# Reordered and re-lagged pipeline stages in the gated edge phase, the GAT edge-message phase and dense2

A Trainium2 kernel in raw Bass, reviewed for correctness before it was run.

## The reference

~~~python
import numpy as np
import jax
import jax.numpy as jnp
def _softmax(x, axis=-1):
    return jax.nn.softmax(x, axis=axis)
def _gelu(x):
    return jax.nn.gelu(x, approximate=True)
def _silu(x):
    return jax.nn.silu(x)
def _sigmoid(x):
    return jax.nn.sigmoid(x)
def _layernorm(x, axis=-1, eps=1e-05):
    m = jnp.mean(x, axis=axis, keepdims=True)
    v = jnp.var(x, axis=axis, keepdims=True)
    return (x - m) / jnp.sqrt(v + eps)
def _scatter_add(tgt, idx, src, axis=0):
    return tgt.at[idx].add(src)
def _segment_sum(src, seg, n):
    return jax.ops.segment_sum(src, seg, n)
kernel_name = 'mk_gnn_resnorm_d4_gnn_r64_22c685'
def setup_inputs(seed: int=0):
    np.random.seed(seed)
    _w = jnp.asarray
    def _rec_inputs():
        import jax
        import jax.numpy as jnp
        _gk = jax.random.key(seed)
        x = -0.000202 + 1 * jax.random.normal(jax.random.fold_in(_gk, 1), (50000, 128), jnp.float32)
        src = jax.random.randint(jax.random.fold_in(_gk, 2), (25000,), 0, 50000, jnp.int32)
        dst = jnp.minimum((50000 * jax.random.uniform(jax.random.fold_in(_gk, 3), (25000,)) ** 2.0).astype(jnp.int32), 49999)
        _o = jnp.argsort(dst, stable=True)
        src = src[_o]
        dst = dst[_o]
        return (x, src, dst)
    x, src, dst = _rec_inputs()
    def _L0_gnn_setup():
        import jax, jax.numpy as jnp
        import numpy as np
        N_NODES = 50000
        N_EDGES = 12500
        DIM = 128
        BN_EPS = 1e-05
        key = jax.random.key(seed)
        ks = jax.random.split(key, 12)
        d = DIM
        s = 1.0 / np.sqrt(d)
        x = jax.random.normal(ks[0], (N_NODES, d), dtype=jnp.float32)
        edge_index = jax.random.randint(ks[1], (2, N_EDGES), 0, N_NODES, dtype=jnp.int64)
        W_msg = jax.random.uniform(ks[2], (d, d), jnp.float32, -s, s)
        b_msg = jax.random.uniform(ks[3], (d,), jnp.float32, -s, s)
        sa = 1.0 / np.sqrt(2 * d)
        W_att = jax.random.uniform(ks[4], (2 * d, 1), jnp.float32, -sa, sa)
        b_att = jax.random.uniform(ks[5], (1,), jnp.float32, -sa, sa)
        W_ih = jax.random.uniform(ks[6], (3 * d, d), jnp.float32, -s, s)
        b_ih = jax.random.uniform(ks[7], (3 * d,), jnp.float32, -s, s)
        W_hh = jax.random.uniform(ks[8], (3 * d, d), jnp.float32, -s, s)
        b_hh = jax.random.uniform(ks[9], (3 * d,), jnp.float32, -s, s)
        gamma = jnp.ones((d,), jnp.float32)
        beta = jnp.zeros((d,), jnp.float32)
        return {'x': x, 'edge_index': edge_index, 'W_msg': W_msg, 'b_msg': b_msg, 'W_att': W_att, 'b_att': b_att, 'W_ih': W_ih, 'b_ih': b_ih, 'W_hh': W_hh, 'b_hh': b_hh, 'gamma': gamma, 'beta': beta}
    _L0_gnn_all = _L0_gnn_setup()
    _L0_gnn_in = {k: v for k, v in _L0_gnn_all.items() if k in ('W_msg', 'b_msg', 'W_att', 'b_att', 'W_ih', 'b_ih', 'W_hh', 'b_hh', 'gamma', 'beta')}
    del _L0_gnn_all
    def _L1_gnn_setup():
        import jax, jax.numpy as jnp
        import numpy as np
        N_NODES = 100000
        N_EDGES = 10000
        IN_DIM = 128
        OUT_DIM = 128
        key = jax.random.key(seed)
        k1, k2, k3, k4 = jax.random.split(key, 4)
        x = jax.random.normal(k1, (N_NODES, IN_DIM), dtype=jnp.float32)
        edge_index = jax.random.randint(k2, (2, N_EDGES), 0, N_NODES, dtype=jnp.int64)
        bound = 1.0 / np.sqrt(IN_DIM)
        W = jax.random.uniform(k3, (OUT_DIM, IN_DIM), minval=-bound, maxval=bound, dtype=jnp.float32)
        b = jax.random.uniform(k4, (OUT_DIM,), minval=-bound, maxval=bound, dtype=jnp.float32)
        return {'x': x, 'edge_index': edge_index, 'W': W, 'b': b}
    _L1_gnn_all = _L1_gnn_setup()
    _L1_gnn_in = {k: v for k, v in _L1_gnn_all.items() if k in ('W', 'b')}
    del _L1_gnn_all
    def _L2_gnn_setup():
        import jax, jax.numpy as jnp
        import numpy as np
        N_NODES = 50000
        N_EDGES = 9375
        IN_DIM = 128
        OUT_DIM = 128
        EPS = 1e-05
        def _layernorm(x, gamma, beta):
            mu = jnp.mean(x, axis=-1, keepdims=True)
            var = jnp.mean(jnp.square(x - mu), axis=-1, keepdims=True)
            return (x - mu) * jax.lax.rsqrt(var + EPS) * gamma + beta
        key = jax.random.key(seed)
        k1, k2, k3 = jax.random.split(key, 3)
        h = jax.random.normal(k1, (N_NODES, IN_DIM), dtype=jnp.float32)
        edge_index = jax.random.randint(k2, (2, N_EDGES), 0, N_NODES, dtype=jnp.int64)
        ln_gamma = jnp.ones((IN_DIM,), dtype=jnp.float32)
        ln_beta = jnp.zeros((IN_DIM,), dtype=jnp.float32)
        W = jax.random.normal(k3, (OUT_DIM, 2 * IN_DIM), dtype=jnp.float32) * (1.0 / np.sqrt(2 * IN_DIM))
        b = jnp.zeros((OUT_DIM,), dtype=jnp.float32)
        return {'h': h, 'edge_index': edge_index, 'ln_gamma': ln_gamma, 'ln_beta': ln_beta, 'W': W, 'b': b}
    _L2_gnn_all = _L2_gnn_setup()
    _L2_gnn_in = {k: v for k, v in _L2_gnn_all.items() if k in ('ln_gamma', 'ln_beta', 'W', 'b')}
    del _L2_gnn_all
    def _L3_gnn_setup():
        import jax, jax.numpy as jnp
        import numpy as np
        N = 50000
        E = 6250
        D_IN = 128
        H = 4
        C = 64
        HC = H * C
        H3 = 6
        D_OUT = 128
        def _gat(x, src, dst, W, a_src, a_dst, b, concat):
            n = x.shape[0]
            h_, c_ = a_src.shape
            h = (x @ W).reshape(n, h_, c_)
            e = (h * a_src).sum(-1)[src] + (h * a_dst).sum(-1)[dst]
            e = jnp.where(e > 0, e, 0.2 * e)
            m = jax.ops.segment_max(e, dst, num_segments=n)
            w = jnp.exp(e - m[dst])
            denom = jax.ops.segment_sum(w, dst, num_segments=n)
            alpha = w / (denom[dst] + 1e-16)
            out = jax.ops.segment_sum(h[src] * alpha[:, :, None], dst, num_segments=n)
            out = out.reshape(n, h_ * c_) if concat else out.mean(axis=1)
            return out + b
        key = jax.random.key(seed)
        ks = jax.random.split(key, 22)
        rn = lambda k, shape, s=0.05: jax.random.normal(k, shape, dtype=jnp.float32) * s
        return {'x': rn(ks[0], (N, D_IN), 1.0), 'edge_index': jax.random.randint(ks[1], (2, E), 0, N, dtype=jnp.int32), 'W1': rn(ks[2], (D_IN, HC)), 'as1': rn(ks[3], (H, C)), 'ad1': rn(ks[4], (H, C)), 'b1': jnp.zeros((HC,), jnp.float32), 's1W': rn(ks[5], (D_IN, HC)), 's1b': jnp.zeros((HC,), jnp.float32), 'W2': rn(ks[6], (HC, HC)), 'as2': rn(ks[7], (H, C)), 'ad2': rn(ks[8], (H, C)), 'b2': jnp.zeros((HC,), jnp.float32), 's2W': rn(ks[9], (HC, HC)), 's2b': jnp.zeros((HC,), jnp.float32), 'W3': rn(ks[10], (HC, H3 * D_OUT)), 'as3': rn(ks[11], (H3, D_OUT)), 'ad3': rn(ks[12], (H3, D_OUT)), 'b3': jnp.zeros((D_OUT,), jnp.float32), 's3W': rn(ks[13], (HC, D_OUT)), 's3b': jnp.zeros((D_OUT,), jnp.float32)}
    _L3_gnn_all = _L3_gnn_setup()
    _L3_gnn_in = {k: v for k, v in _L3_gnn_all.items() if k in ('W1', 'as1', 'ad1', 'b1', 's1W', 's1b', 'W2', 'as2', 'ad2', 'b2', 's2W', 's2b', 'W3', 'as3', 'ad3', 'b3', 's3W', 's3b')}
    del _L3_gnn_all
    return {'x': x, 'src': src, 'dst': dst, 'L0_gnn_W_msg': _L0_gnn_in['W_msg'], 'L0_gnn_b_msg': _L0_gnn_in['b_msg'], 'L0_gnn_W_att': _L0_gnn_in['W_att'], 'L0_gnn_b_att': _L0_gnn_in['b_att'], 'L0_gnn_W_ih': _L0_gnn_in['W_ih'], 'L0_gnn_b_ih': _L0_gnn_in['b_ih'], 'L0_gnn_W_hh': _L0_gnn_in['W_hh'], 'L0_gnn_b_hh': _L0_gnn_in['b_hh'], 'L0_gnn_gamma': _L0_gnn_in['gamma'], 'L0_gnn_beta': _L0_gnn_in['beta'], 'L1_gnn_W': _L1_gnn_in['W'], 'L1_gnn_b': _L1_gnn_in['b'], 'L2_gnn_ln_gamma': _L2_gnn_in['ln_gamma'], 'L2_gnn_ln_beta': _L2_gnn_in['ln_beta'], 'L2_gnn_W': _L2_gnn_in['W'], 'L2_gnn_b': _L2_gnn_in['b'], 'L3_gnn_W1': _L3_gnn_in['W1'], 'L3_gnn_as1': _L3_gnn_in['as1'], 'L3_gnn_ad1': _L3_gnn_in['ad1'], 'L3_gnn_b1': _L3_gnn_in['b1'], 'L3_gnn_s1W': _L3_gnn_in['s1W'], 'L3_gnn_s1b': _L3_gnn_in['s1b'], 'L3_gnn_W2': _L3_gnn_in['W2'], 'L3_gnn_as2': _L3_gnn_in['as2'], 'L3_gnn_ad2': _L3_gnn_in['ad2'], 'L3_gnn_b2': _L3_gnn_in['b2'], 'L3_gnn_s2W': _L3_gnn_in['s2W'], 'L3_gnn_s2b': _L3_gnn_in['s2b'], 'L3_gnn_W3': _L3_gnn_in['W3'], 'L3_gnn_as3': _L3_gnn_in['as3'], 'L3_gnn_ad3': _L3_gnn_in['ad3'], 'L3_gnn_b3': _L3_gnn_in['b3'], 'L3_gnn_s3W': _L3_gnn_in['s3W'], 'L3_gnn_s3b': _L3_gnn_in['s3b']}
def reference(x, src, dst, L0_gnn_W_msg, L0_gnn_b_msg, L0_gnn_W_att, L0_gnn_b_att, L0_gnn_W_ih, L0_gnn_b_ih, L0_gnn_W_hh, L0_gnn_b_hh, L0_gnn_gamma, L0_gnn_beta, L1_gnn_W, L1_gnn_b, L2_gnn_ln_gamma, L2_gnn_ln_beta, L2_gnn_W, L2_gnn_b, L3_gnn_W1, L3_gnn_as1, L3_gnn_ad1, L3_gnn_b1, L3_gnn_s1W, L3_gnn_s1b, L3_gnn_W2, L3_gnn_as2, L3_gnn_ad2, L3_gnn_b2, L3_gnn_s2W, L3_gnn_s2b, L3_gnn_W3, L3_gnn_as3, L3_gnn_ad3, L3_gnn_b3, L3_gnn_s3W, L3_gnn_s3b):
    import jax
    import jax.numpy as jnp
    def _L0_gnn_ref(x, edge_index, W_msg, b_msg, W_att, b_att, W_ih, b_ih, W_hh, b_hh, gamma, beta):
        import jax, jax.numpy as jnp
        import numpy as np
        N_NODES = 50000
        N_EDGES = 12500
        DIM = 128
        BN_EPS = 1e-05
        num_nodes, d = x.shape
        src = edge_index[0]
        dst = edge_index[1]
        xs = x[src]
        xd = x[dst]
        att = jax.nn.sigmoid(xs @ W_att[:d] + xd @ W_att[d:] + b_att)
        messages = (xs @ W_msg + b_msg) * att
        aggregated = jax.ops.segment_sum(messages, dst, num_segments=num_nodes)
        gi = aggregated @ W_ih.T + b_ih
        gh = x @ W_hh.T + b_hh
        i_r, i_z, i_n = jnp.split(gi, 3, axis=1)
        h_r, h_z, h_n = jnp.split(gh, 3, axis=1)
        r = jax.nn.sigmoid(i_r + h_r)
        z = jax.nn.sigmoid(i_z + h_z)
        n = jnp.tanh(i_n + r * h_n)
        h_new = (1.0 - z) * n + z * x
        mean = jnp.mean(h_new, axis=0)
        var = jnp.var(h_new, axis=0)
        return gamma * (h_new - mean) * jax.lax.rsqrt(var + BN_EPS) + beta
    def _L1_gnn_ref(x, edge_index, W, b):
        import jax, jax.numpy as jnp
        import numpy as np
        N_NODES = 100000
        N_EDGES = 10000
        IN_DIM = 128
        OUT_DIM = 128
        src = edge_index[0]
        dst = edge_index[1]
        messages = x[src]
        agg = jax.ops.segment_sum(messages, dst, num_segments=x.shape[0])
        out = jax.nn.relu(agg @ W.T + b)
        return out
    def _L2_gnn_ref(h, edge_index, ln_gamma, ln_beta, W, b):
        import jax, jax.numpy as jnp
        import numpy as np
        N_NODES = 50000
        N_EDGES = 9375
        IN_DIM = 128
        OUT_DIM = 128
        EPS = 1e-05
        def _layernorm(x, gamma, beta):
            mu = jnp.mean(x, axis=-1, keepdims=True)
            var = jnp.mean(jnp.square(x - mu), axis=-1, keepdims=True)
            return (x - mu) * jax.lax.rsqrt(var + EPS) * gamma + beta
        src, dst = (edge_index[0], edge_index[1])
        n = h.shape[0]
        hn = _layernorm(h, ln_gamma, ln_beta)
        ones = jnp.ones((src.shape[0],), dtype=h.dtype)
        deg_out = jnp.clip(jax.ops.segment_sum(ones, src, num_segments=n), 1.0)
        deg_in = jnp.clip(jax.ops.segment_sum(ones, dst, num_segments=n), 1.0)
        inv_sqrt_out = jax.lax.rsqrt(deg_out)
        inv_sqrt_in = jax.lax.rsqrt(deg_in)
        msg_src = hn * inv_sqrt_out[:, None]
        gathered = msg_src[src]
        agg = jax.ops.segment_sum(gathered, dst, num_segments=n)
        message = agg * inv_sqrt_in[:, None]
        cat = jnp.concatenate([hn, message], axis=1)
        return cat @ W.T + b
    def _L3_gnn_ref(x, edge_index, W1, as1, ad1, b1, s1W, s1b, W2, as2, ad2, b2, s2W, s2b, W3, as3, ad3, b3, s3W, s3b):
        import jax, jax.numpy as jnp
        import numpy as np
        N = 50000
        E = 6250
        D_IN = 128
        H = 4
        C = 64
        HC = H * C
        H3 = 6
        D_OUT = 128
        def _gat(x, src, dst, W, a_src, a_dst, b, concat):
            n = x.shape[0]
            h_, c_ = a_src.shape
            h = (x @ W).reshape(n, h_, c_)
            e = (h * a_src).sum(-1)[src] + (h * a_dst).sum(-1)[dst]
            e = jnp.where(e > 0, e, 0.2 * e)
            m = jax.ops.segment_max(e, dst, num_segments=n)
            w = jnp.exp(e - m[dst])
            denom = jax.ops.segment_sum(w, dst, num_segments=n)
            alpha = w / (denom[dst] + 1e-16)
            out = jax.ops.segment_sum(h[src] * alpha[:, :, None], dst, num_segments=n)
            out = out.reshape(n, h_ * c_) if concat else out.mean(axis=1)
            return out + b
        n = x.shape[0]
        loops = jnp.arange(n, dtype=edge_index.dtype)
        src = jnp.concatenate([edge_index[0], loops])
        dst = jnp.concatenate([edge_index[1], loops])
        h = jax.nn.elu(_gat(x, src, dst, W1, as1, ad1, b1, True) + x @ s1W + s1b)
        h = jax.nn.elu(_gat(h, src, dst, W2, as2, ad2, b2, True) + h @ s2W + s2b)
        h = jax.nn.elu(_gat(h, src, dst, W3, as3, ad3, b3, False) + h @ s3W + s3b)
        return h
    edge_index = jnp.stack([src, dst])
    x = _layernorm(x + _L0_gnn_ref(x, edge_index, L0_gnn_W_msg, L0_gnn_b_msg, L0_gnn_W_att, L0_gnn_b_att, L0_gnn_W_ih, L0_gnn_b_ih, L0_gnn_W_hh, L0_gnn_b_hh, L0_gnn_gamma, L0_gnn_beta), axis=-1)
    x = _layernorm(x + _L1_gnn_ref(x, edge_index, L1_gnn_W, L1_gnn_b), axis=-1)
    x = _layernorm(x + _L2_gnn_ref(x, edge_index, L2_gnn_ln_gamma, L2_gnn_ln_beta, L2_gnn_W, L2_gnn_b), axis=-1)
    x = _layernorm(x + _L3_gnn_ref(x, edge_index, L3_gnn_W1, L3_gnn_as1, L3_gnn_ad1, L3_gnn_b1, L3_gnn_s1W, L3_gnn_s1b, L3_gnn_W2, L3_gnn_as2, L3_gnn_ad2, L3_gnn_b2, L3_gnn_s2W, L3_gnn_s2b, L3_gnn_W3, L3_gnn_as3, L3_gnn_ad3, L3_gnn_b3, L3_gnn_s3W, L3_gnn_s3b), axis=-1)
    return x
_drawn_inputs = setup_inputs
def setup_inputs(seed=0):
    import zlib
    import numpy as np
    out = dict(_drawn_inputs(seed))
    spreads = {'L0_gnn_gamma': (1.0, 0.2),
     'L0_gnn_beta': (0.0, 0.1),
     'L2_gnn_ln_gamma': (1.0, 0.2),
     'L2_gnn_ln_beta': (0.0, 0.1),
     'L2_gnn_b': (0.0, 0.1),
     'L3_gnn_b1': (0.0, 0.1),
     'L3_gnn_s1b': (0.0, 0.1),
     'L3_gnn_b2': (0.0, 0.1),
     'L3_gnn_s2b': (0.0, 0.1),
     'L3_gnn_b3': (0.0, 0.1),
     'L3_gnn_s3b': (0.0, 0.1)}
    factors = {'L0_gnn_b_msg': 8.0,
     'L0_gnn_W_att': 4.359,
     'L0_gnn_b_ih': 5.658,
     'L0_gnn_b_hh': 6.341,
     'L3_gnn_as1': 4.303,
     'L3_gnn_ad1': 23.086,
     'L3_gnn_as2': 6.794,
     'L3_gnn_ad2': 75.513,
     'L3_gnn_as3': 8.0,
     'L3_gnn_ad3': 200.0}
    for name, (base, spread) in spreads.items():
        noise = np.random.default_rng([zlib.crc32(name.encode()), seed]).standard_normal(out[name].shape)
        drawn = base * np.exp(spread * noise) if base else spread * noise
        out[name] = jnp.asarray(drawn.astype(out[name].dtype))
    for name, factor in factors.items():
        out[name] = (out[name] * factor).astype(out[name].dtype)
    return out
~~~

## The kernel before

This version passed the check below.

Parts that the change does not touch are left out, as marked.

~~~python
from contextlib import ExitStack, contextmanager
import numpy as np
import concourse.bass as bass
from concourse import mybir
P = 128
N = 50000
E = 25000
D = 128
PER = 4
GROUP = P * PER
GROUPS = -(-N // GROUP)
NPAD = GROUPS * GROUP
LAST_VALID = (N - (GROUPS - 1) * GROUP) // PER
T = 196
EPAD = P * T
RING = 4
ITERS = T // RING
NROW = NPAD + RING * P
RG = RING
H1, C1 = 4, 64
HC = H1 * C1
H3 = 6
HELD = 84
EPS = 1e-5
BIG = 1e30
# ... lines 26 to 28 left out
ALU = mybir.AluOpType
ACT = mybir.ActivationFunctionType
AX = mybir.AxisListType
# ... lines 32 to 56 left out
def build(nc, A, out):
    ctx = ExitStack()
    with ctx:
        def sb(name, shape, dt=F32):
            return ctx.enter_context(nc.sbuf_tensor(name, shape, dt))
        def sem(name):
            return ctx.enter_context(nc.semaphore(name))
        def dram(name, shape):
            return nc.dram_tensor(name, shape, F32).ap()
        K = {"x": A["x"], "dma_sem": sem}
# ... lines 67 to 125 left out
        for n, (h, kb, w) in enumerate(((H1, 1, K["g1w"]), (H1, 2, K["g2w"]), (H3, 2, K["g3w"]))):
            table = (K["x3"], K["h4"], K["h5"])[n]
            pre, held = K[f"pre{n + 3}"], (T, HELD, HELD)[n]
            with (nc.sbuf_tensor(f"alpha{n}", [P, h, T], F32) as alpha,
                  nc.sbuf_tensor(f"hold{n}", [D, held, kb, P], F32) as hold):
# ... lines 131 to 136 left out
ZERO_PARTS = 12
ZC = NROW * D // P // ZERO_PARTS
# ... lines 139 to 142 left out
def prepare(nc, A, K):
    with phase(nc) as (ctx, sems):
        def sb(name, shape, dt=F32):
            return ctx.enter_context(nc.sbuf_tensor("prep_" + name, shape, dt))
        def sem(name):
            s = ctx.enter_context(nc.semaphore("prep_" + name))
# ... lines 149 to 171 left out
        pfirst = ctx.enter_context(nc.psum_tensor("prep_pfirst", [P, 512], F32))
        plast = ctx.enter_context(nc.psum_tensor("prep_plast", [P, 512], F32))
        ptot = ctx.enter_context(nc.psum_tensor("prep_ptot", [P, 2, 512], F32))
# ... lines 175 to 358 left out
def edges(nc, K, tag, table, weight, target):
    gated = tag == "e0"
    X = D if gated else 0
    W = D + 1 if gated else D
    with phase(nc) as (ctx, sems):
        def sb(name, shape, dt=F32):
            return ctx.enter_context(nc.sbuf_tensor(f"{tag}_{name}", shape, dt))
        def sem(name):
            s = ctx.enter_context(nc.semaphore(f"{tag}_{name}"))
# ... lines 368 to 376 left out
        psT = ctx.enter_context(nc.psum_tensor(f"{tag}_psT", [P, 2, 512], F32))
        psY = ctx.enter_context(nc.psum_tensor(f"{tag}_psY", [P, RING, 512], F32))
        psF = ctx.enter_context(nc.psum_tensor(f"{tag}_psF", [P, 512], F32))
# ... lines 380 to 390 left out
        if gated:
            HI = GROUPS * PER
# ... lines 393 to 398 left out
            count = ctx.enter_context(nc.psum_tensor("e0_count", [P, 512], F32))
            s_zero, s_zst, s_iota, s_deg, s_root = sem("zero"), sem("zst"), sem("iota"), sem("deg"), sem("root")
        with nc.Block() as block:
# ... lines 402 to 410 left out
            def _(pool):
                def fetch(i, k):
                    pool.wait_ge(s_slot, i * RING + (k + 1))
                    pool.sem_inc(s_go, 1)
                    if gated:
                        gather(pool, xs[:, k, 0:X], table, slot[:, k, 1:2]).then_inc(s_got[k], 16)
                    gather(pool, xs[:, k, X:X + D], table, slot[:, k, 0:1]).then_inc(s_got[k], 16)
                def put(i, k):
# ... lines 419 to 421 left out
                    scatter_add(pool, target, out_slot[:, k, :], res[:, k, :]).then_inc(s_put[k], 16)
                if gated:
                    pool.iota(iotaI[:, :], pattern=[[1, HI]], base=0, channel_multiplier=0).then_inc(s_iota, 1)
                for k in range(RING):
# ... lines 426 to 433 left out
            def _(v):
                step = Steps(v, s_v)
                def dot(i, k):
                    v.wait_ge(s_got[k], tile_count * i + tile_count)
                    v.tensor_tensor_reduce(junk[:, k, :], xs[:, k, 0:2 * D], K["att"][:, :], 1.0, 0.0, ALU.mult, ALU.add,
                                           logit[:, k:k + 1]).then_inc(s_logit, 1)
                def walk(i, k):
                    message = m[:, k, :] if gated else xs[:, k, :]
                    if gated:
                        v.wait_ge(s_att, upto(i, k))
                        step(v.tensor_scalar(message, xs[:, k, X:X + W], att[:, k:k + 1], None, ALU.mult))
                        v.wait_ge(s_res, upto(i, k, RING))
                    else:
                        v.wait_ge(s_got[k], tile_count * i + tile_count)
                    v.wait_ge(s_turn, upto(i, k, RING))
                    v.wait_ge(s_walk, upto(i, k, 1))
                    v.scalar_tensor_tensor(acc[:, k, :], acc[:, (k - 1) % RING, :], K["cont"][:, bass.ds(i * RING + k, 1)],
                                           message, ALU.mult, ALU.add).then_inc(s_walk, 1)
                    v.tensor_copy(slot[:, k, :], next_index(K, i, k)).then_inc(s_slot, 1)
                def result(i, k):
                    v.wait_ge(s_mm, upto(i, k))
                    v.wait_ge(s_put[k], 16 * i + 16)
                    v.scalar_tensor_tensor(res[:, k, :], K["bmsg"][:, :], acc[:, k, D:W], psY[:, k, 0:D],
                                           ALU.mult, ALU.add).then_inc(s_res, 1)
                v.tensor_copy(slot[:, :, :], K["edge_idx"][:, 0:RING, :]).then_inc(s_slot, RING)
                def codes(i, k):
                    t = bass.ds(i * RING + k, 1)
                    v.wait_ge(s_counted, upto(i, k, RING))
                    v.tensor_scalar(oh_lo[:, k, :], iota[:, 0:P], lo[:, t], None, ALU.is_equal)
                    v.tensor_scalar(oh_hi[:, k, :], iota[:, :], hi[:, t], None, ALU.is_equal).then_inc(s_code, 1)
                if gated:
                    v.memset(xs[:, :, X + D:X + W], 1.0)
                    v.memset(zero_row[:, :], 0.0)
                    prime(v, s_code)
                    src = K["edge_idx"][:, 0:T, 0]
                    v.tensor_scalar(loI[:, :], src, 2, P - 1, ALU.logical_shift_right, ALU.bitwise_and)
                    v.tensor_scalar(hiI[:, :], src, 9, 2, ALU.logical_shift_right, ALU.logical_shift_left)
                    step(v.tensor_scalar(lowI[:, :], src, 3, None, ALU.bitwise_and))
                    v.tensor_copy(lo[:, :], loI[:, :])
                    v.tensor_tensor(hi[:, :], hiI[:, :], lowI[:, :], ALU.add)
                    v.wait_ge(s_iota, 1)
                    step(v.tensor_copy(iota[:, :], iotaI[:, :]))
                    v.memset(zero[:, :], 0.0).then_inc(s_zero, 1)
                step(v.memset(acc[:, RING - 1, :], 0.0))
                prime(v, s_walk)
                turns(v, T, RING, [(dot, 0), (walk, 1), (codes, 0), (result, 3)] if gated else [(walk, 0)], step, int(gated))
                if gated:
                    v.wait_ge(s_counted, T + RING)
                    v.tensor_scalar(deg[:, :], count[:, 0:HI], 1.0, None, ALU.max).then_inc(s_deg, 1)
                    v.wait_ge(s_root, 1)
                    v.reciprocal(K["isq_out"][:, :], deg[:, :])
                v.wait_ge(s_finp, 1)
                v.tensor_copy(fin[:, :], psF[:, 0:D]).then_inc(s_fin, 1)
            @block.tensor
            def _(pe):
                def turn(i, k):
                    pe.wait_ge(s_walk, upto(i, k))
                    pe.wait_ge(s_evac, upto(i, k, 2))
                    pe.transpose(psT[:, k % 2, 0:P], acc[:, k, 0:D], K["ident"][:, :]).then_inc(s_turn, 1)
                def product(i, k):
                    pe.wait_ge(s_evac, upto(i, k))
                    pe.wait_ge(s_res, upto(i, k, RING))
# ... lines 496 to 500 left out
                prime(pe, s_turn, s_mm)
                if gated:
                    prime(pe, s_counted)
                    pe.wait_ge(s_zero, 1)
                    pe.matmul(count[:, 0:HI], zero_row[:, 0:P], zero_row[:, :], start=True, stop=False, skip_group_check=True)
                turns(pe, T, RING, [(turn, 0), (product, 1)] + ([(tally, 0)] if gated else []))
                pe.wait_ge(s_res, T + RING)
                pe.matmul(psF[:, 0:D], K["LL"][:, :], res[:, RING - 1, :], start=True, stop=True).then_inc(s_finp, 1)
            @block.scalar
            def _(act):
                def gate(i, k):
                    act.wait_ge(s_logit, i * RING + (k + 1))
                    act.activation(att[:, k:k + 1], logit[:, k:k + 1], ACT.Sigmoid, bias=K["batt"][:, 0:1]).then_inc(s_att, 1)
                def take(i, k):
                    act.wait_ge(s_turn, upto(i, k))
                    act.wait_ge(s_mm, upto(i, k, RING))
                    act.copy(accT[:, k, :], psT[:, k % 2, 0:P]).then_inc(s_evac, 1)
                    act.wait_ge(s_put[k], 16 * i + 16)
                    act.copy(out_slot[:, k, :], K["scat_idx"][:, bass.ds(i * RING + k, 1)]).then_inc(s_oslot, 1)
                def result(i, k):
                    act.wait_ge(s_mm, upto(i, k))
                    act.wait_ge(s_put[k], 16 * i + 16)
                    if tag == "e1":
                        act.copy(res[:, k, :], psY[:, k, 0:D]).then_inc(s_res, 1)
                    else:
                        act.activation(res[:, k, :], psY[:, k, 0:D], ACT.Copy,
                                       scale=K["isq_in"][:, bass.ds(i * RING + k, 1)]).then_inc(s_res, 1)
                prime(act, s_evac, s_res, s_att)
                turns(act, T, RING, [(gate, 0), (take, 2)] if gated else [(take, 0), (result, 2)])
                if gated:
                    act.wait_ge(s_deg, 1)
                    act.activation(deg[:, :], deg[:, :], ACT.Sqrt).then_inc(s_root, 1)
def gru(nc, A, K):
    with phase(nc) as (ctx, sems):
        def sb(name, shape, dt=F32):
            return ctx.enter_context(nc.sbuf_tensor("gru_" + name, shape, dt))
        def ps(name, ring=1):
            return ctx.enter_context(nc.psum_tensor("gru_" + name, [P, ring, GROUP], F32))
        def sem(name):
            s = ctx.enter_context(nc.semaphore("gru_" + name))
            sems.append(s)
            return s
        x, agg = sb("x", [P, RG, PER, D]), sb("agg", [P, RG, PER, D])
        xT, aT = sb("xT", [D, RG, GROUP]), sb("aT", [D, RG, GROUP])
# ... lines 545 to 550 left out
        s_st = [sem(f"st{b}") for b in range(RG)]
        s_turn = sem("turn")
        s_xT, s_aT = sem("xT"), sem("aT")
        s_mr, s_mz, s_mi = sem("mr"), sem("mz"), sem("mi")
# ... lines 555 to 559 left out
        with nc.Block() as block:
            xg, ag = grouped(A["x"]), grouped(K["agg0"])
            hg = K["hT"].rearrange("d (g n) -> g d n", g=GROUPS)
            @block.sync
            def _(sp):
                def load(i, b):
                    sp.wait_ge(s_turn, upto(i, b, RG))
                    sp.dma_start(flat(x[:, b]), xg[RG * i + b]).then_inc(s_ld[b], 16)
                    sp.dma_start(flat(agg[:, b]), ag[RG * i + b]).then_inc(s_ld[b], 16)
                def store(i, b):
                    sp.wait_ge(s_h, upto(i, b))
# ... lines 571 to 576 left out
            def _(pe):
                def turn(i, b):
                    pe.wait_ge(s_ld[b], 32 * i + 32)
                    pe.wait_ge(s_xT, upto(i, b, 2))
# ... lines 581 to 584 left out
                    last.then_inc(s_turn, 1)
                def product(i, b):
                    pe.wait_ge(s_xT, upto(i, b))
                    pe.wait_ge(s_aT, upto(i, b))
# ... lines 589 to 599 left out
            def _(act):
                def take(i, b):
                    act.wait_ge(s_turn, upto(i, b))
                    act.wait_ge(s_h, upto(i, b, RG))
# ... lines 604 to 618 left out
            def _(v):
# ... lines 620 to 625 left out
                def state(i, b):
# ... lines 627 to 631 left out
                    v.tensor_tensor(h[:, b, :], r[:, b, :], n[:, b, :], ALU.add).then_inc(s_h, 1)
                def stats(i, b):
                    v.wait_ge(s_h, upto(i, b))
                    v.bn_stats(K["stats"][:, g_slot(i, b), :].rearrange("p a b -> p (a b)"), h[:, b, :])
# ... lines 636 to 639 left out
                step(v.bn_stats(K["stats"][:, GROUPS - 1, :], valid))
                v.bn_aggr(mv[:, :], K["stats"][:, :, :].rearrange("p a b -> p (a b)")).then_inc(s_var, 1)
                v.wait_ge(s_sd, 1)
                step(v.reciprocal(sd[:, 1:2], sd[:, 0:1]))
# ... lines 644 to 648 left out
class Norm:
    def __init__(self, sb, sem, tag):
# ... lines 651 to 653 left out
        self.s_gate = sem(tag + "gate")
    def stats(self, v, step, b, u):
        for j in range(PER):
            last = v.bn_stats(self.st[:, b, j, :], u[:, j, :])
# ... lines 658 to 683 left out
    def rows_vector(self, v, step, i, b, out, u):
# ... lines 685 to 689 left out
        return last
def last_half(i, k):
    return half_upto(i, k, 1)
def stored(sp, s_st):
    for b in range(RG):
        sp.wait_ge(s_st[b], 16 * (len(range(b, GROUPS, RG)) + 1))
def stream(sp, s_ld, s_used, loads, stores):
# ... lines 697 to 709 left out
    for _, _, _, s_st, _ in stores:
        stored(sp, s_st)
def flat(ap):
    return ap.rearrange("p j d -> p (j d)")
def rows_of(ap, n=PER):
    return ap.unsqueeze(1).to_broadcast([P, n, ap.shape[1]])
def norm0(nc, A, K):
    with phase(nc) as (ctx, sems):
        def sb(name, shape, dt=F32):
            return ctx.enter_context(nc.sbuf_tensor("n0_" + name, shape, dt))
        def sem(name):
            s = ctx.enter_context(nc.semaphore("n0_" + name))
# ... lines 722 to 725 left out
        pb = ctx.enter_context(nc.psum_tensor("n0_pb", [P, 2, PER, D], F32))
# ... lines 727 to 733 left out
        with nc.Block() as block:
# ... lines 735 to 759 left out
            def _(pe):
                def turn(i, b):
                    pe.wait_ge(s_bT, upto(i, b))
                    pe.wait_ge(s_sum, upto(i, b, 2))
# ... lines 764 to 780 left out
def dense1(nc, K):
    with phase(nc) as (ctx, sems):
        def sb(name, shape, dt=F32):
            return ctx.enter_context(nc.sbuf_tensor("d1_" + name, shape, dt))
        def sem(name):
            s = ctx.enter_context(nc.semaphore("d1_" + name))
# ... lines 787 to 790 left out
        pT = ctx.enter_context(nc.psum_tensor("d1_pT", [P, 2, GROUP], F32))
        pP = ctx.enter_context(nc.psum_tensor("d1_pP", [P, 2, GROUP], F32))
# ... lines 793 to 802 left out
        with nc.Block() as block:
# ... lines 804 to 811 left out
            def _(v):
# ... lines 813 to 824 left out
                def total2(i, b):
                    v.wait_ge(s_mm, upto(i, b))
                    v.wait_ge(s_stp[b], 16 * i + 16)
                    v.tensor_tensor(flat(pre[:, b]), pP[:, b % 2, :], flat(x2[:, b]), ALU.add).then_inc(s_done, 1)
                prime(v, s_used, s_done, na.s_mv, nb.s_mv, nb.s_rs)
                turns(v, GROUPS, RG, [(total, 0), (first, 1), (lambda i, b: nb.inverse(v, step, i, b), 2), (total2, 4)], step, 5)
# ... lines 831 to 846 left out
            def _(pe):
                def turn(i, b):
                    pe.wait_ge(s_hn, upto(i, b))
                    pe.wait_ge(s_hT, upto(i, b, 2))
                    for j in range(PER):
                        last = pe.transpose(pT[:, b % 2, j * P:(j + 1) * P], hn[:, b, j, :], K["ident"][:, :])
                    last.then_inc(s_turn, 1)
                def product(i, b):
                    pe.wait_ge(s_hT, upto(i, b))
                    pe.wait_ge(s_done, upto(i, b, 2))
# ... lines 857 to 862 left out
                prime(pe, s_turn, s_mm)
                turns(pe, GROUPS, RG, [(product, 1), (turn, 0)])
            @block.scalar
            def _(act):
                def take(i, b):
                    act.wait_ge(s_turn, upto(i, b))
                    act.wait_ge(s_mm, upto(i, b, RG))
# ... lines 870 to 880 left out
                prime(act, s_hT, s_w, s_msg, na.s_sd, nb.s_sd)
                turns(act, GROUPS, RG, [(take, 4), (messages, 4), (lambda i, b: na.root(act, K, i, b), 0),
                                        (lambda i, b: nb.root(act, K, i, b), 1), (rows, 2)])
def dense2(nc, K):
    W = HC + 2 * H1
    W3 = D + 2 * H1
    with phase(nc) as (ctx, sems):
        def sb(name, shape, dt=F32):
            return ctx.enter_context(nc.sbuf_tensor("d2_" + name, shape, dt))
        def sem(name):
            s = ctx.enter_context(nc.semaphore("d2_" + name))
            sems.append(s)
            return s
        u, xT = sb("u", [P, RG, PER, D]), sb("xT", [D, RG, GROUP])
        x3 = sb("x3", [P, RG, PER, W3])
        pre = sb("pre", [P, RG, PER, HC])
        pT = ctx.enter_context(nc.psum_tensor("d2_pT", [P, 2, GROUP], F32))
        pP = ctx.enter_context(nc.psum_tensor("d2_pP", [P, PER, 512], F32))
        norm = Norm(sb, sem, "")
        s_ld = [sem(f"ld{b}") for b in range(RG)]
        s_stx, s_stp = ([sem(f"st{c}{b}") for b in range(RG)] for c in "xp")
        s_x3 = sem("x3")
        s_turn, s_xT = sem("turn"), sem("xT")
        s_mm, s_half = sem("mm"), sem("half")
        s_v, s_g = sem("v"), sem("g")
        with nc.Block() as block:
            pg, xg, og = (grouped(K[t]) for t in ("pre2", "x3", "pre3"))
            @block.sync
            def _(sp):
                stream(sp, s_ld, s_x3,
                       [lambda g, b: sp.dma_start(flat(u[:, b]), pg[g])],
                       [(5, s_half, last_half, s_stx, lambda g, b: sp.dma_start(xg[g], flat(x3[:, b]))),
                        (5, s_half, last_half, s_stp, lambda g, b: sp.dma_start(og[g], flat(pre[:, b])))])
            @block.vector
            def _(v):
                step = Steps(v, s_v)
                def stats(i, b):
                    v.wait_ge(s_ld[b], 16 * i + 16)
                    norm.stats(v, step, b, u[:, b])
                def product(i, b):
                    v.wait_ge(s_stp[b], 16 * i + 16)
                    for half in range(2):
                        v.wait_ge(s_mm, half_upto(i, b, half))
                        js = slice(half * PER // 2, (half + 1) * PER // 2)
                        v.tensor_copy(x3[:, b, js, D:W3], pP[:, js, HC:W])
                        v.tensor_tensor(pre[:, b, js], pP[:, js, 0:HC], rows_of(K["g1b"][:, :], PER // 2), ALU.add).then_inc(s_half, 1)
                prime(v, norm.s_mv)
                v.sem_inc(s_half, 2 * RG)
                turns(v, GROUPS, RG, [(stats, 0), (product, 4)], step, 1)
            @block.gpsimd
            def _(g):
                step = Steps(g, s_g)
                prime(g, norm.s_rs)
                turns(g, GROUPS, RG, [(lambda i, b: norm.scale_shift(g, K, step, i, b), 0)], step, 2)
            @block.tensor
            def _(pe):
                def turn(i, b):
                    pe.wait_ge(s_x3, upto(i, b))
                    pe.wait_ge(s_xT, upto(i, b, 2))
                    for j in range(PER):
                        last = pe.transpose(pT[:, b % 2, j * P:(j + 1) * P], x3[:, b, j, 0:D], K["ident"][:, :])
                    last.then_inc(s_turn, 1)
                def product(i, b):
                    pe.wait_ge(s_xT, upto(i, b))
                    for half in range(2):
                        pe.wait_ge(s_half, half_upto(i, b, half, 1))
                        for j in range(half * PER // 2, (half + 1) * PER // 2):
                            last = pe.matmul(pP[:, j, 0:W], xT[:, b, j * P:(j + 1) * P], K["g1d"][:, :], start=True, stop=True)
                        last.then_inc(s_mm, 1)
                prime(pe, s_turn)
                pe.sem_inc(s_mm, 2 * RG)
                turns(pe, GROUPS, RG, [(turn, 0), (product, 1)])
            @block.scalar
            def _(act):
                def take(i, b):
                    act.wait_ge(s_turn, upto(i, b))
                    act.wait_ge(s_half, half_upto(i, b, 1, RG))
                    act.copy(xT[:, b, :], pT[:, b % 2, :]).then_inc(s_xT, 1)
                def rows(i, b):
                    act.wait_ge(s_stx[b], 16 * i + 16)
                    act.wait_ge(s_turn, upto(i, b, RG))
                    norm.rows_scalar(act, i, b, x3[:, b, :, 0:D], u[:, b]).then_inc(s_x3, 1)
                prime(act, s_xT, s_x3)
                turns(act, GROUPS, RG, [(rows, 1), (take, 2)])
def edge_scores(nc, K, n, H, KB, table, alpha, hold, held):
    R = KB * D
    with phase(nc) as (ctx, sems):
        def sb(name, shape, dt=F32):
            return ctx.enter_context(nc.sbuf_tensor(f"es{n}_{name}", shape, dt))
        def sem(name):
            s = ctx.enter_context(nc.semaphore(f"es{n}_{name}"))
# ... lines 972 to 982 left out
        pb = ctx.enter_context(nc.psum_tensor(f"es{n}_pb", [P, 2 * H, P], F32))
        pt = ctx.enter_context(nc.psum_tensor(f"es{n}_pt", [P, 2, 512], F32))
        psT = ctx.enter_context(nc.psum_tensor(f"es{n}_psT", [P, 2, 512], F32))
        s_got = [K["dma_sem"](f"es{n}_got{k}") for k in range(RING)]
        s_slot, s_v, s_go, s_bc, s_pb, s_ends, s_pt = (sem("slot"), sem("v"), sem("go"), sem("bc"), sem("pb"),
                                                       sem("ends"), sem("pt"))
        s_diff, s_turn, s_evac = sem("diff"), sem("turn"), sem("evac")
        s_arg, s_exp = sem("arg"), sem("exp")
        with nc.Block() as block:
# ... lines 992 to 1000 left out
            def _(v):
                def scores(i, k):
                    v.wait_ge(s_got[k], 32 * i + 32)
                    v.tensor_copy(rows[:, bass.ds(i * RING + k, 1), :, :].rearrange("p t s h -> p (t s) h"), got[:, k, :, R:])
                    v.tensor_copy(slot[:, k, :], next_index(K, i, k)).then_inc(s_slot, 1)
                def difference(i, k):
                    v.wait_ge(s_got[k], 32 * i + 32)
                    v.wait_ge(s_turn, upto(i, k, RING))
# ... lines 1009 to 1064 left out
            def _(pe):
                def turn(i, k):
                    pe.wait_ge(s_diff, i * RING + (k + 1))
                    pe.wait_ge(s_evac, upto(i, k, 2))
# ... lines 1069 to 1084 left out
            def _(act):
                def take(i, k):
                    act.wait_ge(s_turn, upto(i, k))
                    act.copy(hold[:, bass.ds(i * RING + k, 1)].rearrange("d t a b -> d (t a b)"),
# ... lines 1089 to 1094 left out
def edge_messages(nc, K, n, H, KB, weight, table, target, alpha, hold, held):
    C = C1 if n < 2 else D
    W = H * C
    O = W if n < 2 else D
    with phase(nc) as (ctx, sems):
        def sb(name, shape, dt=F32):
            return ctx.enter_context(nc.sbuf_tensor(f"em{n}_{name}", shape, dt))
        def sem(name):
            s = ctx.enter_context(nc.semaphore(f"em{n}_{name}"))
# ... lines 1104 to 1107 left out
        R = KB * D
# ... lines 1109 to 1114 left out
        psT = ctx.enter_context(nc.psum_tensor(f"em{n}_psT", [P, 2, 512], F32))
        psY = ctx.enter_context(nc.psum_tensor(f"em{n}_psY", [P, 2, 512 * (-(-W // 512))], F32))
        psF = ctx.enter_context(nc.psum_tensor(f"em{n}_psF", [P, 512], F32))
# ... lines 1118 to 1120 left out
        s_diff = sem("diff")
        s_turn = sem("turn")
        s_evac = sem("evac")
        s_mm = sem("mm")
        s_walk = sem("walk")
        s_oslot, s_v = sem("oslot"), sem("v")
        s_fin, s_finp = sem("fin"), sem("finp")
        s_finput = K["dma_sem"](f"em{n}_finput")
        s_y = sem("y")
        s_heads = sem("heads")
        s_psY = s_y if n < 2 else s_heads
        with nc.Block() as block:
            @block.gpsimd
            def _(pool):
# ... lines 1135 to 1144 left out
                for k in range(RING):
                    pool.dma_start(prime_tile[:, k, :], K["x"][0:P, 0:4]).then_inc(s_put[k], 16)
                turns(pool, held, RING, [(put, 0)])
                turns(pool, T, RING, [(fetch, 0), (put, RING)], start=held)
                for k in range(RING):
                    pool.wait_ge(s_put[k], 16 * (ITERS + 1))
# ... lines 1151 to 1154 left out
            def _(v):
                step = Steps(v, s_v)
                def difference(i, k):
                    v.wait_ge(s_got[k], 32 * i + (32 - 32 * (held // RING)))
                    v.wait_ge(s_turn, upto(i, k, RING))
                    v.tensor_tensor(diff[:, k, :], got[:, k, 0, 0:R], got[:, k, 1, 0:R], ALU.subtract).then_inc(s_diff, 1)
                    v.tensor_copy(slot[:, k, :], next_index(K, i, k)).then_inc(s_slot, 1)
                def weigh(i, k):
                    v.wait_ge(s_mm, upto(i, k))
                    v.wait_ge(s_walk, upto(i, k, RING))
# ... lines 1165 to 1167 left out
                def total(i, k):
                    v.wait_ge(s_heads, upto(i, k))
                    v.wait_ge(s_walk, upto(i, k, RING))
                    v.tensor_reduce(y[:, k, :], heads[:, k].rearrange("p h c -> p c h"), AX.X, ALU.add).then_inc(s_y, 1)
                def walk(i, k):
                    v.wait_ge(s_y, upto(i, k))
                    v.wait_ge(s_walk, upto(i, k, 1))
                    v.wait_ge(s_put[k], 16 * i + 16)
                    v.scalar_tensor_tensor(acc[:, k, :], acc[:, (k - 1) % RING, :], K["cont"][:, bass.ds(i * RING + k, 1)],
                                           y[:, k, :], ALU.mult, ALU.add).then_inc(s_walk, 1)
                v.tensor_copy(slot[:, :, :], K["edge_idx"][:, held:held + RING, :]).then_inc(s_slot, RING)
                v.sem_inc(s_slot, held)
                v.sem_inc(s_diff, held)
                step(v.memset(acc[:, RING - 1, :], 0.0))
                prime(v, s_walk, s_y)
                message = weigh if n < 2 else total
                turns(v, held, RING, [(message, 0), (walk, 1)])
                turns(v, T, RING, [(difference, 0), (message, 2), (walk, 3)], start=held)
                v.wait_ge(s_finp, 1)
                v.tensor_copy(fin[:, :], psF[:, 0:O]).then_inc(s_fin, 1)
            @block.tensor
            def _(pe):
                def turn(i, k):
                    pe.wait_ge(s_diff, i * RING + (k + 1))
                    pe.wait_ge(s_evac, upto(i, k, 2))
                    for kb in range(KB):
                        last = pe.transpose(psT[:, k % 2, kb * P:(kb + 1) * P], diff[:, k, kb * D:(kb + 1) * D],
                                            K["ident"][:, :])
                    last.then_inc(s_turn, 1)
                def product(i, k):
                    pe.wait_ge(s_evac, upto(i, k))
                    pe.wait_ge(s_psY, upto(i, k, 2))
                    for c0 in range(0, W, 512):
                        c1 = min(W, c0 + 512)
                        for kb in range(KB):
                            rhs = weight[:, c0:c1] if KB == 1 else weight[:, kb, c0:c1]
                            last = pe.matmul(psY[:, k % 2, c0:c1], dT[:, k, kb, :], rhs, start=(kb == 0), stop=(kb == KB - 1))
                    last.then_inc(s_mm, 1)
                prime(pe, s_turn, s_mm)
                pe.sem_inc(s_turn, held)
                turns(pe, held, RING, [(product, 0)])
                turns(pe, T, RING, [(turn, 0), (product, 1)], start=held)
                pe.wait_ge(s_walk, T + RING)
                pe.matmul(psF[:, 0:O], K["LL"][:, :], acc[:, RING - 1, :], start=True, stop=True).then_inc(s_finp, 1)
            @block.scalar
            def _(act):
                def take(i, k):
                    act.wait_ge(s_turn, upto(i, k))
                    act.wait_ge(s_mm, upto(i, k, RING))
                    act.copy(dT[:, k].rearrange("d a b -> d (a b)"), psT[:, k % 2, 0:KB * P]).then_inc(s_evac, 1)
                def take_held(i, k):
                    act.wait_ge(s_mm, upto(i, k, RING))
                    act.copy(dT[:, k].rearrange("d a b -> d (a b)"),
                             hold[:, bass.ds(i * RING + k, 1)].rearrange("d t a b -> d (t a b)")).then_inc(s_evac, 1)
                def index(i, k):
                    act.wait_ge(s_put[k], 16 * i + 16)
                    act.copy(out_slot[:, k, :], K["scat_idx"][:, bass.ds(i * RING + k, 1)]).then_inc(s_oslot, 1)
                def weigh(i, k):
                    act.wait_ge(s_mm, upto(i, k))
                    act.wait_ge(s_y, upto(i, k, RING))
                    for h in range(H):
                        last = act.activation(heads[:, k, h, :], psY[:, k % 2, h * C:(h + 1) * C], ACT.Copy,
                                              scale=alpha[:, h, bass.ds(i * RING + k, 1)])
                    last.then_inc(s_heads, 1)
                prime(act, s_evac, s_heads)
                turns(act, held, RING, [(take_held, 0)] + ([(weigh, 1)] if n == 2 else []) + [(index, 1)])
                turns(act, T, RING, [(take, 0)] + ([(weigh, 2)] if n == 2 else []) + [(index, 3)], start=held)
def dense_gat(nc, K, n, pre_in, table, weight, bias, pre_out):
    H = (H1, H3)[n]
    O = (HC, D)[n]
    W = O + 2 * H
    with phase(nc) as (ctx, sems):
        def sb(name, shape, dt=F32):
            return ctx.enter_context(nc.sbuf_tensor(f"dg{n}_{name}", shape, dt))
        def sem(name):
            s = ctx.enter_context(nc.semaphore(f"dg{n}_{name}"))
            sems.append(s)
            return s
        x, e = (sb(c, [P, RG, PER, HC]) for c in "xe")
        h = sb("h", [P, RG, PER, HC + 2 * H])
        hT = sb("hT", [D, RG, 2, GROUP])
        pre = sb("pre", [P, RG, PER, O])
        pT = ctx.enter_context(nc.psum_tensor(f"dg{n}_pT", [P, 2, GROUP], F32))
        pP = ctx.enter_context(nc.psum_tensor(f"dg{n}_pP", [P, PER, 512], F32))
        s_ld = [sem(f"ld{b}") for b in range(RG)]
        s_sth, s_stp = ([sem(f"st{c}{b}") for b in range(RG)] for c in "hp")
        s_e = sem("e")
        s_h = sem("h")
        s_turn = sem("turn")
        s_hT = sem("hT")
        s_mm, s_half = sem("mm"), sem("half")
        s_v = sem("v")
        with nc.Block() as block:
            ig, hg, og = grouped(pre_in), grouped(table), grouped(pre_out)
            @block.sync
            def _(sp):
                stream(sp, s_ld, s_h,
                       [lambda g, b: sp.dma_start(flat(x[:, b]), ig[g])],
                       [(4, s_half, last_half, s_sth, lambda g, b: sp.dma_start(hg[g], flat(h[:, b]))),
                        (4, s_half, last_half, s_stp, lambda g, b: sp.dma_start(og[g], flat(pre[:, b])))])
            @block.scalar
            def _(act):
                def exp(i, b):
                    act.wait_ge(s_ld[b], 16 * i + 16)
                    act.wait_ge(s_h, upto(i, b, RG))
                    act.activation(e[:, b], x[:, b], ACT.Exp).then_inc(s_e, 1)
                def take(i, b):
                    act.wait_ge(s_turn, upto(i, b))
                    act.wait_ge(s_mm, half_upto(i, b, 1, RG))
                    act.copy(hT[:, b], pT[:, :, :]).then_inc(s_hT, 1)
                prime(act, s_hT, s_e)
                turns(act, GROUPS, RG, [(exp, 0), (take, 1)])
            @block.vector
            def _(v):
                step = Steps(v, s_v)
                def elu(i, b):
                    v.wait_ge(s_e, upto(i, b))
                    step(v.tensor_scalar(flat(e[:, b]), flat(e[:, b]), 1.0, -1.0, ALU.min, ALU.add))
                    v.wait_ge(s_sth[b], 16 * i + 16)
                    v.wait_ge(s_turn, upto(i, b, RG))
                    v.scalar_tensor_tensor(h[:, b, :, 0:HC], x[:, b], 0.0, e[:, b], ALU.max, ALU.add).then_inc(s_h, 1)
                def product(i, b):
                    v.wait_ge(s_stp[b], 16 * i + 16)
                    for half in range(2):
                        v.wait_ge(s_mm, half_upto(i, b, half))
                        js = slice(half * PER // 2, (half + 1) * PER // 2)
                        v.tensor_copy(h[:, b, js, HC:], pP[:, js, O:W])
                        v.tensor_tensor(pre[:, b, js], pP[:, js, 0:O], rows_of(bias[:, :], PER // 2), ALU.add).then_inc(s_half, 1)
                prime(v, s_h)
                v.sem_inc(s_half, 2 * RG)
                turns(v, GROUPS, RG, [(elu, 0), (product, 2)], step, 1)
            @block.tensor
            def _(pe):
                def turn(i, b):
                    pe.wait_ge(s_h, upto(i, b))
                    pe.wait_ge(s_hT, upto(i, b, 1))
# ... lines 1304 to 1306 left out
                    last.then_inc(s_turn, 1)
                def product(i, b):
                    pe.wait_ge(s_hT, upto(i, b))
                    for half in range(2):
                        pe.wait_ge(s_half, half_upto(i, b, half, 1))
                        for j in range(half * PER // 2, (half + 1) * PER // 2):
                            for kb in range(2):
# ... lines 1314 to 1319 left out
def final(nc, K, out):
    with phase(nc) as (ctx, sems):
        def sb(name, shape, dt=F32):
            return ctx.enter_context(nc.sbuf_tensor("l_" + name, shape, dt))
        def sem(name):
            s = ctx.enter_context(nc.semaphore("l_" + name))
# ... lines 1326 to 1371 left out
def kernel(**inputs):
# ... lines 1373 to 1397 left out
    A = {k: nc.dram_tensor("in_" + k, v.shape, mybir.dt.from_np(v.dtype), kind="ExternalInput").ap()
         for k, v in arrays.items()}
    out = nc.dram_tensor("out", (NPAD, D), F32, kind="ExternalOutput").ap()
# ... lines 1401 to 1404 left out
~~~

## The change

Each engine runs its stages for staggered items inside one tick. The change issues the stages that finish older items before the stages that start a new one, on Vector and Scalar in `edges` (gated) and on Vector, Tensor and Scalar in `edge_messages`, so that an engine does not stall on fresh gathers while older work is ready. In `dense2` the Vector `product` lag goes from 4 to 3 and both store lags from 5 to 4, which shortens the pipeline. The arithmetic, the buffers and the semaphores stay the same.

~~~diff
--- before.py
+++ after.py
@@ -475,9 +475,9 @@
                     step(v.tensor_copy(iota[:, :], iotaI[:, :]))
                     v.memset(zero[:, :], 0.0).then_inc(s_zero, 1)
                 step(v.memset(acc[:, RING - 1, :], 0.0))
                 prime(v, s_walk)
-                turns(v, T, RING, [(dot, 0), (walk, 1), (codes, 0), (result, 3)] if gated else [(walk, 0)], step, int(gated))
+                turns(v, T, RING, [(walk, 1), (result, 3), (codes, 0), (dot, 0)] if gated else [(walk, 0)], step, int(gated))
                 if gated:
                     v.wait_ge(s_counted, T + RING)
                     v.tensor_scalar(deg[:, :], count[:, 0:HI], 1.0, None, ALU.max).then_inc(s_deg, 1)
                     v.wait_ge(s_root, 1)
@@ -525,9 +525,9 @@
                     else:
                         act.activation(res[:, k, :], psY[:, k, 0:D], ACT.Copy,
                                        scale=K["isq_in"][:, bass.ds(i * RING + k, 1)]).then_inc(s_res, 1)
                 prime(act, s_evac, s_res, s_att)
-                turns(act, T, RING, [(gate, 0), (take, 2)] if gated else [(take, 0), (result, 2)])
+                turns(act, T, RING, [(take, 2), (gate, 0)] if gated else [(take, 0), (result, 2)])
                 if gated:
                     act.wait_ge(s_deg, 1)
                     act.activation(deg[:, :], deg[:, :], ACT.Sqrt).then_inc(s_root, 1)
 def gru(nc, A, K):
@@ -908,10 +908,10 @@
             @block.sync
             def _(sp):
                 stream(sp, s_ld, s_x3,
                        [lambda g, b: sp.dma_start(flat(u[:, b]), pg[g])],
-                       [(5, s_half, last_half, s_stx, lambda g, b: sp.dma_start(xg[g], flat(x3[:, b]))),
-                        (5, s_half, last_half, s_stp, lambda g, b: sp.dma_start(og[g], flat(pre[:, b])))])
+                       [(4, s_half, last_half, s_stx, lambda g, b: sp.dma_start(xg[g], flat(x3[:, b]))),
+                        (4, s_half, last_half, s_stp, lambda g, b: sp.dma_start(og[g], flat(pre[:, b])))])
             @block.vector
             def _(v):
                 step = Steps(v, s_v)
                 def stats(i, b):
@@ -925,9 +925,9 @@
                         v.tensor_copy(x3[:, b, js, D:W3], pP[:, js, HC:W])
                         v.tensor_tensor(pre[:, b, js], pP[:, js, 0:HC], rows_of(K["g1b"][:, :], PER // 2), ALU.add).then_inc(s_half, 1)
                 prime(v, norm.s_mv)
                 v.sem_inc(s_half, 2 * RG)
-                turns(v, GROUPS, RG, [(stats, 0), (product, 4)], step, 1)
+                turns(v, GROUPS, RG, [(stats, 0), (product, 3)], step, 1)
             @block.gpsimd
             def _(g):
                 step = Steps(g, s_g)
                 prime(g, norm.s_rs)
@@ -1181,9 +1181,9 @@
                 step(v.memset(acc[:, RING - 1, :], 0.0))
                 prime(v, s_walk, s_y)
                 message = weigh if n < 2 else total
                 turns(v, held, RING, [(message, 0), (walk, 1)])
-                turns(v, T, RING, [(difference, 0), (message, 2), (walk, 3)], start=held)
+                turns(v, T, RING, [(message, 2), (walk, 3), (difference, 0)], start=held)
                 v.wait_ge(s_finp, 1)
                 v.tensor_copy(fin[:, :], psF[:, 0:O]).then_inc(s_fin, 1)
             @block.tensor
             def _(pe):
@@ -1205,9 +1205,9 @@
                     last.then_inc(s_mm, 1)
                 prime(pe, s_turn, s_mm)
                 pe.sem_inc(s_turn, held)
                 turns(pe, held, RING, [(product, 0)])
-                turns(pe, T, RING, [(turn, 0), (product, 1)], start=held)
+                turns(pe, T, RING, [(product, 1), (turn, 0)], start=held)
                 pe.wait_ge(s_walk, T + RING)
                 pe.matmul(psF[:, 0:O], K["LL"][:, :], acc[:, RING - 1, :], start=True, stop=True).then_inc(s_finp, 1)
             @block.scalar
             def _(act):
@@ -1230,9 +1230,9 @@
                                               scale=alpha[:, h, bass.ds(i * RING + k, 1)])
                     last.then_inc(s_heads, 1)
                 prime(act, s_evac, s_heads)
                 turns(act, held, RING, [(take_held, 0)] + ([(weigh, 1)] if n == 2 else []) + [(index, 1)])
-                turns(act, T, RING, [(take, 0)] + ([(weigh, 2)] if n == 2 else []) + [(index, 3)], start=held)
+                turns(act, T, RING, ([(weigh, 2)] if n == 2 else []) + [(index, 3), (take, 0)], start=held)
 def dense_gat(nc, K, n, pre_in, table, weight, bias, pre_out):
     H = (H1, H3)[n]
     O = (HC, D)[n]
     W = O + 2 * H
~~~

## The check

The check is the build for the chip, then a run in the instruction-level simulator with its race detector on. The run must end, and the outputs must be finite and agree with the reference within bounds. The ways it can end:

A. it passes
B. a data race: two accesses to the same memory (SBUF, PSUM or DRAM) that nothing orders, a PSUM bank conflict among them
C. a semaphore race: a wait that different increments can meet, or an increment or clear that is not ordered with a wait and can change what the wait sees
D. deadlock or hang: instructions wait on each other for ever, whether the build finds the cycle, the simulator stops, or the run times out
E. NaN or inf turns up in an output or on the way
F. wrong values: finite, but they differ from the reference by more than the check allows
G. a read of memory that was never written or still holds another tile's data, or an access out of bounds
H. the build refuses the kernel: no space, an operand or instruction that the hardware rules do not allow, or a check of the builder such as low-precision accumulation
I. the chip stops the program with an error

## The review, before the run

`turns`, `upto`, `prime` and `stream` are not shown. Their uses imply that a stage of lag L handles item t−L at tick t, in list order. They also imply that `prime` adds RING and that `upto(i,k,b)` means "b items back is done". No wait or increment is edited. The open questions are a cycle through the new program order and an ordering that an earlier wait on the same engine used to give.

**Gated edges, deadlock.** Vector tick t is now walk(t−1), result(t−3), codes(t), dot(t).
- walk(t−1) needs gate(t−1), at Scalar tick t−1 behind take(t−3). That take needs turn(t−3), hence walk(t−3) at Vector tick t−2.
- result(t−3) needs product(t−3), at PE tick t−2 behind turn(t−2). It needs walk(t−2) (Vector tick t−1) and take(t−3) (Scalar tick t−1).
- codes(t) needs tally(t−4), which sits behind product(t−5) on PE. Both are older.
- dot(t) needs fetch(t), which needs walk(t−4). The put lag on the pool queue is hidden. With a lag of RING, the put ahead of fetch(t) is item t−5, whose result was at Vector tick t−2. A lag of 3 also works.
- Scalar take(t−2), now ahead of gate(t), needs walk(t−2) at Vector tick t−1 and put(t−6). Neither depends on gate(t).

**Gated edges, races.**
- `xs[k]`: fetch(n+4) waits for the `s_slot` increment of walk(n). By then dot(n) is known complete through `v.wait_ge(s_att, upto(i, k))`, and the `tensor_scalar` through `step`.
- `logit[k]`: dot(n+4) follows walk(n), which saw gate(n) finish. `att[k]`: gate(n+4) waits for dot(n+4), which follows walk(n).
- `acc[k]` keeps its `s_turn` and `s_res` waits. `res[k]` keeps `s_put`. `oh_lo`/`oh_hi` keep `s_counted`.
- codes(0) now runs before dot(0). `lo`, `hi` and `iota` were finished before the loop by `step(v.tensor_copy(iota...))`.
- There is still one `step` per item, at the same lag.

**edge_messages, deadlock.** For n=0, `held` is T, so the reordered loop is empty. For n=1 and 2 it runs items 84 to 195.
- n=1: weigh(t−2) needs product(t−2) (PE tick t−1), take(t−2), turn(t−2) and difference(t−2), all from older Vector ticks.
- n=2: total(t−2) needs Scalar weigh(t−2), first in Scalar tick t. Ahead of it is take(t−1), needing turn(t−1) and difference(t−1) at Vector tick t−1. The old Scalar order put take(t), hence difference(t), ahead of weigh(t−2). Moving `difference` last on Vector alone would have closed a cycle, but Scalar is reordered with it.
- walk(t−3) and index(t−3) need put(t−7), at pool tick t−3 behind fetch(t−3), which needs difference(t−7).

**edge_messages, races.** Product(t−1) before turn(t) loses only `s_diff(t)` and `s_evac(t-2)`. It waits for `s_evac` of t−1 itself and for `s_psY` two items back. `psT` alternates between two banks under `s_evac`. `heads`, `y`, `dT`, `acc` and `out_slot` each keep their own reuse wait.

**dense2.**
- Store(t−4) needs Vector product(t−4), now at tick t−1: the same distance as before.
- product(t−3) needs PE product(t−3), behind turn(t−2). That needs rows(t−2), hence stats(t−2) and store_x(t−6) at sync tick t−2, which needs Vector product(t−6) at tick t−3. No cycle.
- `pre[b]` is guarded by `s_stp[b]`, `x3[b]` by `s_stx[b]` through rows, and `pP` halves by `s_half`. Lag 4 with RG=4 already occurs in `dense_gat`.
- Each item still takes one Vector step, so the 98 groups, not a multiple of 4, give the same counts.

**Shapes and numerics.** Shapes, PSUM bank counts, the accumulation chain and the order of scatter-adds are unchanged.

The least trusted place is the n=2 chain across Vector, PE and Scalar in `edge_messages`, where three reorders must agree. They do. What remains is the hidden code: the put lag in `edges` and how `turns` treats a first stage with a nonzero lag together with `start`. Other phases already list a lagged stage first.

A 0.90, B 0.03, C 0.01, D 0.04, E 0.002, F 0.01, G 0.003, H 0.003, I 0.002

Forecast: A

## The result

The version passed the check.

## Which parts matter

Each of these was run through the same check:

- the change without its part at lines 912 to 913 (from `[(5, s_half, last_half, s_stx, lambda g, b: sp.dma_start(xg[g], flat(x`) of the kernel before: passed the check
- the change without its part at lines 1185 to 1185 (from `turns(v, T, RING, [(difference, 0), (message, 2), (walk, 3)], start=he`) of the kernel before: passed the check
- the change without its part at lines 1209 to 1234 (from `turns(pe, T, RING, [(turn, 0), (product, 1)], start=held)`) of the kernel before: deadlocked ("DeadlockException: Deadlock detected! / simulate(): machine quiescent with 5 timeline(s) still parked — deadlock: /   core 0 I-10229: parked on SemWait { wait: SyncWait { sync_type: semaphore, id: 176, ant_name: Some("em2_oslot"), wait_mode: sem_ge_reg, wait_value: None, wait_reg: Some("Pool_tmp_10225") }, receive_overhead_ns: 8 }")

## Why

**What the change had to keep.** No wait, increment or buffer was edited. The risk lies in each engine's program order: a stage that waits must never stand ahead of the stage that, through other engines, lets it proceed. `turns` and the body of `stream` are not shown. The counts below read them as running a stage of lag L on item t−L at tick t, in list order.

**`edge_messages`, n=2, the riskiest place.**
- Vector tick t now runs `total(t−2)`, `walk(t−3)`, `difference(t)`.
- Scalar tick t runs `weigh(t−2)`, `index(t−3)`, `take(t)`.
- PE tick t runs `product(t−1)`, `turn(t)`.

`total` waits with `v.wait_ge(s_heads, upto(i, k))` for `weigh(t−2)`, the first stage of Scalar tick t. The stage just ahead of it is `take(t−1)`, which needs `turn(t−1)`. That needs `difference(t−1)`, which ended Vector tick t−1. The chain always leads to an earlier Vector tick, so it ends.

**The run that decides.** The change without lines 1209 to 1234 has the new Vector order with the old PE and Scalar orders, and it deadlocked.
- In that version, `total(t−2)` stands ahead of `difference(t)` on Vector. On Scalar, `take(t)` stands ahead of `weigh(t−2)` and `index(t−3)`.
- Vector waits at `total(t−2)` for `weigh(t−2)`. Scalar waits at `take(t)` for `turn(t)`. PE waits at `turn(t)`, on `pe.wait_ge(s_diff, i * RING + (k + 1))`, for `difference(t)`. That stage is behind `total(t−2)`, so the ring is closed.
- The message prints a Pool wait on `em2_oslot`. `index` raises `s_oslot`, and `index` is stuck behind `take` and `weigh`. Pool is therefore a victim of the ring and not a member of it.
- In phase n=1, `weigh` runs on Vector and waits on `s_mm` from `product(t−2)`, which needs no `difference` newer than `difference(t−1)`. This fits the `em2` name in the message.

The run without line 1185 has the old Vector order with the new PE and Scalar orders, and it passed. So the Vector reorder depends on lines 1209 to 1234, and those do not depend on it.

**Which half of that part is needed.** By reading, the Scalar line alone breaks the ring. With `[(turn, 0), (product, 1)]` kept on PE, the newest stage ahead of `product(t−2)` is `turn(t−1)`, which is old enough. Neither half was run alone.

**Gated `edges`.** `walk` keeps lag 1, so the `gate(t−1)` it waits for needs `dot(t−1)` from the tick before. At lag 0 in first place, `walk(t)` would wait for `gate(t)`, which waits for a `dot(t)` placed later in the same tick (not run). `xs[k]` stays safe: `fetch` waits on `s_slot`, which `walk` raises, and `walk` first waits on `v.wait_ge(s_att, upto(i, k))`, so `dot` has finished reading.

**`dense2`.** Sync's store of item t−4 needs Vector `product(t−4)`, at Vector tick t−1, one tick back as before. The run without lines 912 to 913 kept store lag 5 with Vector lag 3 and passed, so the store lags are not what holds it up. `pre`, `x3` and `pP` stay guarded by `s_stp`, `s_stx` and `s_half`.

**Not settled.** No run isolates the `edges` reorders or the Vector lag of 3. The put lag on the pool queue in `edges` is in lines left out. Nothing shown tells whether the version is faster.

## On a chip

No chip run is shown, so speed and behaviour under real DMA timing stay open. The ordering argued above rests on semaphore waits and on each engine's program order, and not on latencies. The Trainium skill's PSUM page says that two engines that access one bank and quadrant at the same time raise an error on silicon, and the change leaves every PSUM wait as it was.

## The review in hindsight

The forecast was right. The step that decided it is the n=2 trace: "Moving `difference` last on Vector alone would have closed a cycle, but Scalar is reordered with it." The run without lines 1209 to 1234 deadlocked in the n=2 phase, as that sentence says, and the full change passed. The review followed the wait through `weigh`, `take`, `turn` and `difference` with tick numbers, which is what separates the two versions.

One sentence is too broad. The review says of the n=2 chain that "three reorders must agree". By reading, only Vector and Scalar must agree: the old PE order puts `product(t−2)` behind `turn(t−1)`, which needs nothing newer than `difference(t−1)`. That point was not run on its own.

The doubts it left on `turns` and on the put lag in `edges` concern lines that are left out. They were stated as doubts.

## What to carry to other kernels

When stages are reordered inside a software-pipelined loop, write one tick per engine with item numbers and follow each wait back through the other engines; no path may come back to a stage that stands at or after the waiting one in that engine's own program order. A reorder on one engine can be safe only together with a reorder on another, so check each engine's new order against both the new and the old orders of the rest: here Vector's alone deadlocked, while the Scalar and PE orders without it passed. The wait that a deadlock message prints may be a victim downstream, so look for the ring behind it.
